# A change to a kernel

A Trainium2 kernel in raw Bass. Each change is traced through the code before it is run; then its result is given, and at the end why.

## The inputs

From the reference program:

~~~python
kernel_name = 'mk_cond_seq_d2_seqx_r2_331cf4'
~~~

The reference program's inputs, by name, type and shape:

~~~text
x: float32 [4, 1024, 512]
cond_1024: float32 [4, 512]
L0_cond_ln_g: float32 [512]
L0_cond_ln_b: float32 [512]
L0_cond_Wg: float32 [512, 512]
L0_cond_bg: float32 [512]
L0_cond_Wb: float32 [512, 512]
L0_cond_bb: float32 [512]
L0_cond_Wqkv: float32 [1536, 512]
L0_cond_bqkv: float32 [1536]
L0_cond_Wp: float32 [512, 512]
L0_cond_bp: float32 [512]
L0_cond_W1: float32 [2048, 512]
L0_cond_b1: float32 [2048]
L0_cond_W2: float32 [512, 2048]
L0_cond_b2: float32 [512]
L1_cond_g1: float32 [512]
L1_cond_w_ada1: float32 [1024, 512]
L1_cond_b_ada1: float32 [1024]
L1_cond_w_qkv: float32 [1536, 512]
L1_cond_b_qkv: float32 [1536]
L1_cond_w_proj: float32 [512, 512]
L1_cond_b_proj: float32 [512]
L1_cond_g2: float32 [512]
L1_cond_w_ada2: float32 [1024, 512]
L1_cond_b_ada2: float32 [1024]
L1_cond_w_fc1: float32 [2048, 512]
L1_cond_b_fc1: float32 [2048]
L1_cond_w_fc2: float32 [512, 2048]
L1_cond_b_fc2: float32 [512]
~~~

## The kernel

This version passes the check below. Parts that the changes do not touch are left out, as marked.

~~~python
from contextlib import ExitStack
from itertools import islice
import concourse.bass as bass
from concourse import mybir
FP32, BF16, F32R = mybir.dt.float32, mybir.dt.bfloat16, mybir.dt.float32r
ALU = mybir.AluOpType
ACT = mybir.ActivationFunctionType
AX = mybir.AxisListType
P = 128
B, T, D = 4, 1024, 512
H, HD = 16, 32
FF = 2048
TT = T // P
# ... lines 14 to 35 left out
VECTORS = [("ln_g", KC), ("ln_b", KC), ("bg", KC), ("bb", KC), ("g1", KC), ("g2", KC), ("b_ada1", 2 * KC), ("b_ada2", 2 * KC)]
ROW = {name: sum(n for _, n in VECTORS[:i]) for i, (name, _) in enumerate(VECTORS)}
ROWS = sum(n for _, n in VECTORS)
class Chain:
    def __init__(self, eng, sem, start=0, total=None):
        self.eng, self.sem, self.start, self.total, self.n = eng, sem, start, total, 0
    def mark(self, ins):
        self.n += 1
        return ins.then_inc(self.sem, 1)
    def wait(self):
        self.eng.wait_ge(self.sem, self.start + self.n)
    def wait_alone(self):
        self.wait()
# ... lines 49 to 68 left out
class Pending:
    mods = wq = dws = xq = dq_row = dq_col = w_hi = None
    shared = xv = tok = stage = att = w = wp = w1 = w2 = mod_r = x = b1 = b2 = stage_at = own_at = None
def prepare(nc, ins, mods, wq, dws):
    Pending.mods, Pending.wq, Pending.dws = mods, wq, dws
    Pending.xq = nc.dram_tensor("xq1", [B, P, TT, D], BF16).ap()
    Pending.dq_row = nc.dram_tensor("dq1_row", [B, T], FP32).ap()
    Pending.dq_col = nc.dram_tensor("dq1_col", [B, P, TT], FP32).ap()
    Pending.w_hi = nc.dram_tensor("w0_hi", [P, 6, T], FP32).ap()
class Attention:
# ... lines 79 to 101 left out
    def __init__(self, nc, ctx, sems, name, scale, out_scale, ident, stage, staged, values, tok, ps, prior=None):
# ... lines 103 to 155 left out
    def setup_pool(self, pool):
        ch = Chain(pool, self.s_set)
        def fill(ap, value):
            ch.mark(pool.memset(ap, value))
            ch.wait()
# ... lines 161 to 164 left out
        for u, sums in enumerate((3 * HD, 0)):
            for r in range(0, P, HD):
                if r != sums:
                    ch.mark(pool.affine_select(out=self.fold[:, u, 0:HD], in_=self.fold[:, u, 0:HD], compare_op=ALU.not_equal,
                                               fill=1.0, base=-r, pattern=[[-1, HD]], channel_multiplier=1))
                    ch.wait()
# ... lines 171 to 205 left out
    def run_sp(self, sp, b, late, after, extra=None, ready=None):
# ... lines 207 to 228 left out
    def sums(self, pool, N, M, j):
# ... lines 230 to 234 left out
        pair = pool.tensor_tensor(tile, self.key_tile(u, kt), self.key_tile(u, kt + 1), ALU.add)
        if kt + 2 < TT:
# ... lines 237 to 239 left out
            pool.tensor_tensor(tile, tile, self.key_tile(u, kt + 2), ALU.add).then_inc(self.s_sum, 1)
# ... lines 241 to 351 left out
    def warm(self, act, b):
        act.wait_ge(self.s_one, b)
        act.activation(self.one[:, :], self.ident[:, 0:1], ACT.Exp).then_inc(self.s_one, 1)
# ... lines 355 to 372 left out
    def reduce_chunk(self, dve, N, k, c):
        dve.wait_ge(self.s_mx, CHUNKS * N + c + 1)
        dve.reduce_max(self.mxs[:, k % 2, c:c + 1], self.mx[self.mx_ring[CHUNKS * k + c]], axis=AX.X).then_inc(self.s_mxr, 1)
    def m_parts(self, dve, N, j):
        dve.wait_ge(self.s_mxr, CHUNKS * (N + 1) + self.MX_CREDIT)
        m = self.mxs[:, j % 2, :].rearrange("p (t h) -> p t h", h=2)
        dve.tensor_reduce(self.mp[:, :, 0], m, AX.X, ALU.max, negate=True).then_inc(self.s_neg, 1)
        dve.tensor_reduce(self.mp[:, :, 1].bitcast(F32R), m, AX.X, ALU.max).then_inc(self.s_neg, 1)
        dve.wait_ge(self.s_mt, N + 1)
        dve.tensor_reduce(self.mh[:, 0:TT], m, AX.X, ALU.max, negate=True).then_inc(self.s_mhi, 1)
        dve.wait_ge(self.s_neg, 2 * (N + 1))
        dve.wait_ge(self.s_mhi, N + 1)
        with self.nc.allow_low_precision(reason="what fp32r leaves of an fp32 value fits fp32r"):
            dve.tensor_reduce(self.mh[:, TT:2 * TT], self.mp[:, :, :], AX.X, ALU.add).then_inc(self.s_mlo, 1)
    def divide(self, dve, U, u, n):
# ... lines 388 to 391 left out
        dve.scalar_tensor_tensor(self.tok[:, 4 * u:4 * u + 4, bass.ds(n * HD, HD)], o[:, :, 0:HD], self.out_scale,
                                 self.rec[:, u, :].rearrange("p (t a) -> p t a", a=1).broadcast_to([P, 4, HD]),
                                 ALU.mult, ALU.mult).then_inc(self.s_o, 1)
# ... lines 395 to 419 left out
def layer0(nc, ins, mod, x_in, x_out, ss1, ident, ps):
    ctx, sems = ExitStack(), Semaphores(nc)
    with ctx:
# ... lines 423 to 431 left out
        Pending.xv, h_lo = kept("xv", [P, TT, D], "h_lo", [P, TT, KC, P])
        Pending.tok, h_hi = kept("tok", [P, TT, D], "h_hi", [P, KC, T])
        xv, tok, h_lo, h_hi = Pending.xv[:, :, :], Pending.tok[:, :, :], h_lo[:, :, :, :], h_hi[:, :, :]
        Pending.stage_at = nc.sbuf_base
        stage = Pending.stage = [keep.enter_context(nc.sbuf_tensor(n, [P, KC, T], F32R)) for n in ("qh", "ql", "kh", "kl")]
        s_hi, s_lo = sem("hi"), sem("lo")
        att = Pending.att = Attention(nc, keep, sems, "a_", 1.0, float(D) ** -0.5, ident, stage, (s_hi, s_lo), xv, tok, ps)
# ... lines 439 to 455 left out
        am1 = sb("am1", [P, 5, TT], FP32)
# ... lines 457 to 461 left out
        mod_r = late[0][:, KC * D:(KC + 2) * D].rearrange("p (i d) -> p i d", i=2)
        bp = late[0][:, (KC + 2) * D:(KC + 3) * D]
        oT = late[1].rearrange("p (k t) -> p k t", k=KC)
        h1 = late[2].rearrange("p (t d) -> p t d", t=TT)
# ... lines 466 to 489 left out
        s_y, s_xb, s_h1 = sem("y"), sem("xb"), sem("h1")
        s_var1, s_sd1, s_zt, s_hb, s_x1, s_ss = (sem(n) for n in ("var1", "sd1_ok", "zt", "hb", "x1", "ss_ok"))
# ... lines 492 to 497 left out
        s_g1_in, s_sd2, s_v1, s_n1, s_n2 = (sem(n) for n in ("g1_in", "sd2", "v_next", "n1", "n2"))
        s_sc1, s_rnd1, s_q1, s_dq, s_qout = (sem(n) for n in ("sc1", "rnd1", "q1", "dq", "q1_out"))
        s_dqt, s_dqrow = sem("dq_t_ps"), sem("dq_row_ok")
        s_rr, s_xr, s_vl = sem("root_inv"), sem("x_rooted"), sem("v_last")
        tail_home = lambda b, t: ps[:, t, :] if t < 6 or b == B - 1 else xs[:, t, :]
        UN = 2 * KC
# ... lines 504 to 515 left out
        buf = lambda b: xs if b < B - 1 else xv
        g1 = att.sum[:, 2:4, :]
# ... lines 518 to 522 left out
        cut = lambda t, g: t[:, :, 0:2 * D].rearrange("p k (s q c) -> p k s q c", s=2, q=KC)[:, :, :, g, :]
# ... lines 524 to 553 left out
        with nc.Block() as block:
            @block.sync
            def _(sp):
# ... lines 557 to 586 left out
                def quantized(b):
# ... lines 588 to 594 left out
                    sp.dma_start(Pending.dq_col[b, :, :], am1[:, 4, :]).then_inc(s_qout, 16)
                    sp.wait_ge(s_dqrow, b + 1)
                    sp.dma_start(Pending.dq_row[b, :].rearrange("(t p) -> t p", p=P), dq_t).then_inc(s_qout, 16)
                def batch(b, last):
                    def late():
# ... lines 600 to 602 left out
                        sp.dma_start(h1, x_in[bass.ds(b * T, T), :].rearrange("(t p) d -> p t d", p=P)).then_inc(s_res, 16)
                        sp.dma_start(wp, ins["wpT"].rearrange("(k p) n -> p k n", p=P)).then_inc(s_late, 16)
                        sp.dma_start(mod_r.rearrange("p i d -> p (i d)"),
# ... lines 606 to 616 left out
                    if b:
                        sp.wait_ge(s_n2, TT * b)
# ... lines 619 to 631 left out
                    sp.wait_ge(att.s_pv, att.ROUNDS * H // 2 * (b + 1) + att.PV_CREDIT)
                    if last:
                        sp.wait_ge(s_qout, OUTS)
                        for j in range(2):
                            sp.dma_start(att.q[j][:, :].bitcast(BF16), Pending.xq[0, :, 4 * j:4 * j + 4, :].rearrange("p t d -> p (t d)")).then_inc(s_next, 16)
                    if not last:
                        for g in range(3):
                            load_hi(g)
                        weights(b + 1, (0, 1))
                    if b == 0:
                        sp.wait_ge(s_wout, 32)
                    sp.dma_start(g1.rearrange("p i d -> p (i d)"), rows(mods[1][b, :, :].rearrange("i d -> (i d)"), P)).then_inc(s_g1_in, 16)
                    if not last:
                        sp.wait_ge(s_wsum, done(b + 1) + 2)
                        weights(b + 1, (2, 3))
                    for t in range(TT):
                        sp.wait_ge(s_x1, TT * b + t + 1 + 1)
                        sp.dma_start(x_out[bass.ds(b * T + t * P, P), :], xs[:, t, :]).then_inc(s_store, 16)
                    if last:
                        quantized(b)
                sp.sem_inc(s_store, 16)
                batches(sp, first, batch)
                sp.wait_ge(s_store, 16 * TT * B + 16)
                sp.wait_ge(s_qout, OUTS * B)
                sp.wait_ge(s_next, 16 * 4)
            @block.gpsimd
            def _(pool):
                pool.memset(unit[:, :], 1.0).then_inc(s_unit, 1)
                pool.wait_ge(s_unit, 1)
                att.setup_pool(pool)
                def shift(b):
                    pool.wait_ge(s_g1_in, 16 * (b + 1))
                    for t in range(TT):
                        pool.wait_ge(s_n1, TT * (b + 1))
                        pool.tensor_tensor(buf(b)[:, t, :], buf(b)[:, t, :], g1[:, 1, :], ALU.add).then_inc(s_n2, 1)
                def batch(b, last):
                    if b:
                        shift(b - 1)
                    for n, j in enumerate(ORDER(b)) if b else ():
                        i, a, c, k, cols = PIECES[b][j]
                        pool.wait_ge(s_tern, done(b) + n + 1)
                        pool.dma_start(wq[TERNARY[i][0]][:, a:a + k, c:c + cols],
                                       ternary(b, j).rearrange("p (k n) -> p k n", k=k)).then_inc(s_wout, 16)
                    if b == 0:
                        pool.wait_ge(s_rowse, 1)
                        for i in range(2):
                            pool.dma_start(mods[i + 1].rearrange("b i (k p) -> (b i k) p", p=P),
                                           mod_t[2 * B * KC * i:2 * B * KC * (i + 1), :]).then_inc(s_wout, 16)
                    if b == 0:
                        pool.wait_ge(s_gout[2], 16)
                        pool.wait_ge(s_gout[3], 16)
                        pool.wait_ge(s_gout[KC], 32)
                    pool.wait_ge(s_vp, TT * (b + 1))
                    pool.memset(att.k[3][96:98, :].bitcast(FP32), 1.0).then_inc(s_ones, 1)
                    pool.wait_ge(s_ones, b + 1)
# ... lines 687 to 695 stand in the diff
            def _(pe):
                def front(b, prior):
                    for n, (c, k) in enumerate(HALVES):
                        if k == 0:
                            pe.wait_ge(s_z, TT * b + 4 * (c + 1))
                        if b == 0 and n == 4:
                            pe.wait_ge(s_mod0, 1)
                            pe.transpose(mod0_ps, mod_p[:, :], ident).then_inc(s_mt0, 1)
                            pe.wait_ge(s_unit, 1)
                            pe.wait_ge(s_cd, 1)
                            pe.matmul(cam_ps, unit[0:B, :], cam[:, 1:1 + B], start=True, stop=True).then_inc(s_cb, 1)
                        if b == 0 and n == 7:
                            pe.wait_ge(s_rows0, 1)
                        if prior is not None:
                            if n < 6:
                                pe.wait_ge(s_x1, TT * prior + n + 1 + 1)
                            else:
                                pe.wait_ge(s_h1, TT * prior + n + 1)
                        for i in range(4):
                            mm = pe.transpose(ps[:, n, i * P:(i + 1) * P], xn[:, 4 * c + i, k * P:(k + 1) * P], ident)
                        mm.then_inc(s_tr, 1)
                def token_scales(b):
                    pe.wait_ge(s_dq, b + 1)
                    pe.transpose(dq_ps, am1[:, 4, :], ident).then_inc(s_dqt, 1)
                def first(b):
                    pe.wait_ge(s_ct, 16)
                    for i, landed in enumerate((s_wg, s_wb)):
                        pe.wait_ge(landed, 16)
                        for k in range(KC):
                            mm = pe.matmul(gb_row_ps[:, i, :], cT[:, k, :], wgb[:, i, k, :], start=k == 0, stop=k == KC - 1)
                        mm.then_inc(s_gb, 1)
                    pe.wait_ge(s_small, 16 * (1 + len(VECTORS)))
                    pe.transpose(vec_ps, vrow, ident[0:ROWS, 0:ROWS]).then_inc(s_vt_ps, 1)
                    for i in range(2):
                        pe.wait_ge(s_gbc, i + 1)
                        for c in range(KC):
                            mm = pe.transpose(gb_ps[:, i, c, :], gb_rows[:, i, c * P:(c + 1) * P], ident[0:B, 0:B])
                    mm.then_inc(s_gbt, 1)
                    front(0, None)
                    pe.wait_ge(s_w, 16 * 3)
                    pe.wait_ge(att.s_set, att.SET)
                    att.credits_pe(pe)
                def batch(b, last):
                    def ready(g, i):
                        if b == 0:
                            pe.wait_ge((s_ghi, s_glo)[i], KC + 2 if g == KC else g + 1)
                        elif i == 0:
                            pe.wait_ge(s_gin[g], (32 if g == KC else 16) * b)
                    for v in range(2 * UN + TT):
                        g = min(v // 4, KC)
                        if v in (0, 2):
                            pe.wait_ge(s_trA, UN * b + KC * (v // 2 + 1))
                        if v == 0:
                            pe.wait_ge(s_trD, UN * b + 1)
                        if v % 4 == 0 and v <= 2 * UN:
# ... lines 751 to 821 left out
            def _(act):
# ... lines 823 to 864 left out
                def rounded(b, t):
                    act.activation(buf(b)[:, t, :], buf(b)[:, t, :], ACT.Identity, bias=MAGIC, scale=am1[:, 3, t:t + 1]).then_inc(s_rnd1, 1)
                def batch(b, last):
# ... lines 868 to 883 left out
                                rounded(b - 1, t)
                    for v, (m, c) in enumerate(UNITS):
                        act.wait_ge(s_qk, 2 * UN * b + v + 1)
                        if b and v in (1, 5):
                            act.wait_ge(s_x1, TT * b + 1 - (TT - 2 if v == 1 else 0))
                        hi = stage[0] if m < KC else stage[2]
                        act.activation(hi[:, m % KC, c * HALF:(c + 1) * HALF], ps[:, bank(v), :], ACT.Identity,
                                       bias=bqk[:, m:m + 1]).then_inc(s_hi, 1)
                        if b == 0 and v % 4 == 1:
                            split(v // 4 + 1)
                        if b and v == 0:
                            square(b - 1, TT - 3)
                            square(b - 1, TT - 2)
                        if b and v == 1:
                            square(b - 1, TT - 1)
                            root(b - 1)
                        unit_work(v)
                    for v in range(2 * UN, 2 * UN + TT):
                        unit_work(v)
                    att.m_row(act, H * b, 0, 1)
                    act.wait_ge(s_emb, 1)
                    act.wait_ge(s_qout, OUTS * b)
                    att.warm(act, b)
                    att.run_act(act, b, upper=lambda: act.wait_ge(s_wout, 16 * (2 + done(b + 1) - done(1))))
                    for n, (c, k) in enumerate(HALVES):
                        if k % 2 == 0:
                            act.wait_ge(s_op, UN * b + n + 1)
                            act.activation(oT[:, k, c * HALF:(c + 1) * HALF], ps[:, n, :], ACT.Copy).then_inc(s_opA, 1)
                    if not last:
                        roots(b + 1)
                    for t in range(TT + 5 if last else TT + 1):
                        if 1 <= t <= TT:
                            act.wait_ge(s_nm, TT * b + t)
                            act.activation(tail_home(b, t - 1), h1[:, t - 1, :], ACT.Identity, bias=nm[:, t - 1:t], scale=rs[1][:, t - 1:t]).then_inc(s_zt, 1)
                        if t < TT:
                            act.wait_ge(s_var1, TT * b + t + 1)
                            act.activation(sd[1][:, t:t + 1], mv[1][:, t, 1:2], ACT.Sqrt, bias=LN_EPS).then_inc(s_sd1, 1)
                        if 3 <= t < (TT + 3 if last else TT):
                            if not last:
                                act.wait_ge(s_wsum, done(b + 1) + (t - 2) // 2)
                            square(b, t - 3)
                            if last:
                                act.wait_ge(s_ss, TT * b + t - 2 + 1)
                                act.activation(r1[:, 0, t - 3:t - 2], ss1[:, TT * b + t - 3:TT * b + t - 2], ACT.Sqrt, bias=RMS_EPS, scale=1.0 / D).then_inc(s_sd2, 1)
                        if last and t >= 4 and t - 4 < TT:
                            act.wait_ge(s_rr, t - 3)
                            act.activation(ps[:, t - 4, :], xs[:, t - 4, :], ACT.Copy, scale=r1[:, 1, t - 4:t - 3]).then_inc(s_xr, 1)
                        if not last and t in (3, 5):
                            act.wait_ge(s_ss, TT * b + t - 2 + 1)
                            absolute(b + 1, (t - 3) // 2)
                        if not last and t == 6:
                            modulate(b + 1, range(2))
                    if not last:
                        modulate(b + 1, range(2, UN))
                        act.wait_ge(s_wsum, done(b + 1) + 2)
                    if last:
                        act.wait_ge(s_sc1, b + 1)
                        for t in range(TT):
                            rounded(b, t)
                act.sem_inc(s_ss, 1)
                batches(act, first, batch)
                act.wait_ge(s_ss, TT * B + 1)
            @block.vector
            def _(dve):
                FRONT, TAIL = TT + 1 + TT - 1 + 1, 3 * TT + TT + 2
                def stats(ch, t):
                    ch.mark(dve.bn_stats(st[:, t, :], xn[:, t, :]))
                def aggregate(ch):
                    ch.wait_alone()
                    for t in range(TT):
                        ins_ = dve.bn_aggr(mv[0][:, t, :], st[:, t, :])
                        if t < TT - 1:
                            ch.mark(ins_)
                    ins_.then_inc(s_var, 1)
                def normalize(ch, b):
                    dve.wait_ge(s_sd, b + 1)
                    dve.wait_ge(s_var, b + 1)
                    ch.mark(dve.reciprocal(rs[0][:, :], sd[0][:, :]))
                    ch.wait()
                    for t in range(TT):
                        dve.tensor_scalar(xn[:, t, :], xn[:, t, :], mv[0][:, t, 0:1], rs[0][:, t:t + 1],
                                          ALU.subtract, ALU.mult).then_inc(s_z, 1)
                    ch.close()
                def exact(b, k):
                    n = KC + k
                    dve.wait_ge(s_tr, UN * b + n + 1)
                    dve.tensor_scalar(ps[:, n, :], ps[:, n, :], mod_col(b, 0, k), mod_col(b, 1, k), ALU.mult, ALU.add).then_inc(s_trG, 1)
                def rest(b, n):
                    c, k = HALVES[n]
                    dve.wait_ge(s_trA, UN * b + n + 1)
                    if c == 0:
                        dve.wait_ge(s_trF, KC * b + k + 1)
                    dve.tensor_tensor(h_lo[:, 4 * c:4 * c + 4, k, :], ps[:, n, :].rearrange("p (t c) -> p t c", c=P),
                                      h_hi[:, k, c * HALF:(c + 1) * HALF].rearrange("p (t c) -> p t c", c=P),
                                      ALU.subtract).then_inc(s_trD, 1)
                def modulate(b, half):
                    for k in range(KC):
                        if half == 0:
                            exact(b, k)
                        rest(b, KC * half + k)
                def split(g):
                    if g < KC:
                        dve.wait_ge(s_ghi, g + 1)
                        dve.tensor_tensor(cut(w_lo, g), cut(w, g), group(g), ALU.subtract).then_inc(s_glo, 1)
                        return
                    for i in range(2):
                        dve.wait_ge(s_ghi, KC + i + 1)
                        dve.tensor_tensor(w_lo[:, 2 * i:2 * i + 2, 2 * D:3 * D], w[:, 2 * i:2 * i + 2, 2 * D:3 * D], value_hi(i),
                                          ALU.subtract).then_inc(s_glo, 1)
                def vectors(ch):
                    for i in range(2):
                        dve.wait_ge(s_gb, i + 1)
                        dve.tensor_copy(gb_rows[:, i, :], gb_row_ps[:, i, :]).then_inc(s_gbc, 1)
                    dve.wait_ge(s_small, 16 * (1 + len(VECTORS)))
                    ch.mark(dve.tensor_reduce(cam[:, 0:1], c4, AX.X, ALU.max, apply_absolute_value=True))
                    ch.wait()
                    dve.tensor_scalar(cam[:, 1:1 + B], ident[0:B, 0:B], cam[:, 0:1], None, ALU.mult).then_inc(s_cd, 1)
                    dve.wait_ge(s_vt_ps, 1)
                    ch.mark(dve.tensor_copy(vT[:, :], vec_ps))
# ... lines 1003 to 1005 left out
                def conditions(ch):
                    dve.wait_ge(s_cb, 1)
                    ch.mark(dve.tensor_scalar(cs[:, 0, :], cam_ps, Q_EPS, None, ALU.max))
                def condition_bits(ch):
                    ch.wait()
                    ch.mark(dve.reciprocal(cs[:, 1, :], cs[:, 0, :]))
                    ch.mark(dve.tensor_scalar(cs[:, 3, :], cs[:, 0, :], 1.0 / 127.0, None, ALU.mult))
                    ch.wait()
                    ch.mark(dve.tensor_scalar(cs[:, 2, :], cs[:, 1, :], 127.0, None, ALU.mult))
                    ch.wait()
                    ch.mark(dve.tensor_tensor(emb[:, 0, 0:KC, :], cT[:, :, :], along(2, KC), ALU.mult))
                    ch.wait()
                    ch.mark(dve.tensor_scalar(emb[:, 0, KC:2 * KC, :], emb[:, 0, 0:KC, :], MAGIC, None, ALU.add))
                    ch.wait()
                    ch.mark(dve.tensor_scalar(cqT[:, :, :], emb[:, 0, KC:2 * KC, :], MAGIC, None, ALU.subtract))
                def style(ch):
                    ch.wait()
                    dve.wait_ge(s_gbt, 1)
                    gam, bet = emb[:, 1, 0:KC, :], emb[:, 1, KC:2 * KC, :]
                    ch.mark(dve.tensor_tensor(gam, gb_ps[:, 0, :, :], across("bg"), ALU.add))
                    ch.mark(dve.tensor_tensor(bet, gb_ps[:, 1, :, :], across("bb"), ALU.add))
                    ch.wait()
                    ch.mark(dve.tensor_tensor(table(mod_p[:, :], 0), gam, across("ln_g"), ALU.mult))
                    ch.mark(dve.tensor_tensor(gam, gam, across("ln_b"), ALU.mult))
                    ch.wait()
                    dve.tensor_tensor(table(mod_p[:, :], 1), bet, gam, ALU.add).then_inc(s_mod0, 1)
                NEXT = 1 + TT + 2
                def inverse_roots(ch, b):
                    dve.wait_ge(s_sd2, b + 1)
                    ch.mark(dve.reciprocal(r1[:, 1, :], r1[:, 0, :]))
                    ch.wait()
                    dve.wait_ge(s_g1_in, 16 * (b + 1))
                def modulated(b, t):
                    dve.scalar_tensor_tensor(buf(b)[:, t, :], xs[:, t, :], r1[:, 1, t:t + 1], g1[:, 0, :], ALU.mult, ALU.mult).then_inc(s_n1, 1)
                def largest(ch, b, t):
                    dve.wait_ge(s_n2, TT * b + t + 1)
                    ch.mark(dve.tensor_reduce(am1[:, 0, t:t + 1], buf(b)[:, t, :], AX.X, ALU.max, apply_absolute_value=True))
                def scales(ch, b):
                    ch.wait()
                    if b:
                        dve.wait_ge(s_qout, OUTS * b)
                    ch.mark(dve.tensor_scalar(am1[:, 1, :], am1[:, 0, :], Q_EPS, None, ALU.max))
                    ch.wait()
                    ch.mark(dve.reciprocal(am1[:, 2, :], am1[:, 1, :]))
                    dve.tensor_scalar(am1[:, 4, :], am1[:, 1, :], dws[:, W_AT["qkv"]:W_AT["qkv"] + 1], 1.0 / 127.0, ALU.mult, ALU.mult).then_inc(s_dq, 1)
                    ch.wait()
                    dve.tensor_scalar(am1[:, 3, :], am1[:, 2, :], 127.0, None, ALU.mult).then_inc(s_sc1, 1)
# ... lines 1053 to 1063 left out
                def embeddings():
                    ch = Chain(dve, s_ve)
                    dve.wait_ge(s_emb, 1)
                    for i in range(2):
                        ch.mark(dve.tensor_scalar(cs[:, 4 + i, :], cs[:, 3, :], dws[:, i:i + 1], None, ALU.mult))
                    ch.wait()
                    for i in range(2):
                        ch.mark(dve.tensor_tensor(emb[:, i, :, :], emb_ps[:, i, :, :], along(4 + i, 2 * KC), ALU.mult))
                    ch.wait()
                    for i in range(2):
                        ch.mark(dve.tensor_tensor(emb[:, i, 0:KC, :], emb[:, i, 0:KC, :], across(f"b_ada{i + 1}"), ALU.add))
                    ch.wait()
                    for i in range(2):
                        t = mod_e[:, 2 * B * KC * i:2 * B * KC * (i + 1)]
                        ch.mark(dve.scalar_tensor_tensor(table(t, 0), emb[:, i, 0:KC, :], 1.0, across(f"g{i + 1}"), ALU.add, ALU.mult))
                        ch.mark(dve.tensor_tensor(table(t, 1), emb[:, i, KC:2 * KC, :], across(f"b_ada{i + 1}", KC, KC), ALU.add))
                    ch.wait()
# ... lines 1081 to 1102 left out
                def batch(b, last):
                    for v in range(2 * UN + TT):
                        if v < 2 * UN:
# ... lines 1106 to 1109 left out
                            dve.scalar_tensor_tensor(lo[:, m % KC, cols], ps[:, bank(v), :], bqk[:, m:m + 1],
                                                     hi[:, m % KC, cols], ALU.add, ALU.subtract).then_inc(s_lo, 1)
                        else:
                            t = v - 2 * UN
                            dve.wait_ge(s_vp, TT * b + t + 1)
                            dve.tensor_tensor(xv[:, t, :], ps[:, bank(v), :], bv[:, :], ALU.add).then_inc(s_val, 1)
# ... lines 1116 to 1119 left out
                        if v == INV_AT[b]:
                            dve.wait_ge(s_tot, b + 1)
                            for name in STREAMS[b]:
                                i = W_AT[name]
                                chw.mark(dve.tensor_scalar(dws[:, i:i + 1], total(i), 1.0 / (TERNARY[i][1] * P * TERNARY[i][2]),
                                                           Q_EPS, ALU.mult, ALU.max))
                                chw.wait()
                                dve.reciprocal(inv[:, i:i + 1], dws[:, i:i + 1]).then_inc(s_inv, 1)
                        if b:
                            if v == SD_AT:
                                chn = Chain(dve, s_v1, NEXT * (b - 1), NEXT)
                                inverse_roots(chn, b - 1)
                                dve.wait_ge(s_store, 16 * TT * b + 16)
                            if NORM_AT <= v < NORM_AT + TT // 2:
                                for t in (2 * (v - NORM_AT), 2 * (v - NORM_AT) + 1):
                                    modulated(b - 1, t)
                            if LARGEST_AT <= v < LARGEST_AT + TT:
                                largest(chn, b - 1, v - LARGEST_AT)
                            if v == SCALE_AT:
                                scales(chn, b - 1)
                                chn.close()
                            if BITS_AT <= v < BITS_AT + TT // 2:
                                for t in (2 * (v - BITS_AT), 2 * (v - BITS_AT) + 1):
                                    eight_bits(b - 1, t)
                            if v == DQROW_AT:
                                token_rows(b - 1)
                        if v in TERN_AT[b]:
                            n = TERN_AT[b].index(v)
                            j = ORDER(b)[n]
                            dve.wait_ge(s_wr, done(b) + n + 1)
                            if n:
                                dve.wait_ge(s_tern, done(b) + n)
                            if b and n == 2:
                                dve.wait_ge(s_wout, 16 * (2 + done(b) - done(1) + 2))
                            dve.tensor_scalar(piece(b, j), piece(b, j), MAGIC, 1.0, ALU.subtract, ALU.min).then_inc(s_clip, 1)
                            dve.wait_ge(s_clip, done(b) + n + 1)
                            dve.tensor_scalar(ternary(b, j), piece(b, j), -1.0, None, ALU.max).then_inc(s_tern, 1)
                        if b == 0 and v == MODE_AT:
                            embeddings()
                        if b == 0 and v == ROWSE_AT:
                            dve.wait_ge(s_mte, 1)
                            dve.wait_ge(s_mout, 16)
                            dve.tensor_copy(mod_t[:, :], mode_ps).then_inc(s_rowse, 1)
                    ch = Chain(dve, s_vf, FRONT * (b + 1), FRONT)
                    def spare(i):
                        if i == 0:
                            dve.wait_ge(s_res, 16 * (b + 1))
                            dve.wait_ge(s_late, 48 * (b + 1))
                            if not last:
                                dve.wait_ge(s_x, 16 * (b + 2))
                        if i < TT:
                            dve.tensor_tensor(h1[:, i, :], h1[:, i, :], bp, ALU.add).then_inc(s_xb, 1)
                            if not last:
                                stats(ch, i)
                        if i == TT and not last:
                            aggregate(ch)
                    att.run_dve(dve, b, spare)
                    for n, (c, k) in enumerate(HALVES):
                        if k % 2 == 1:
                            dve.wait_ge(s_op, UN * b + n + 1)
                            dve.tensor_copy(oT[:, k, c * HALF:(c + 1) * HALF], ps[:, n, :]).then_inc(s_opD, 1)
                    if not last:
                        normalize(ch, b + 1)
                    cht = Chain(dve, s_vt, TAIL * b, TAIL)
# ... lines 1184 to 1190 stand in the diff
                            dve.tensor_tensor(h1[:, t, :], ps[:, t, :], h1[:, t, :], ALU.add).then_inc(s_h1, 1)
                        if 1 <= t <= TT:
                            dve.wait_ge(s_sd1, TT * b + t)
                            cht.mark(dve.reciprocal(rs[1][:, t - 1:t], sd[1][:, t - 1:t]))
                            cht.wait()
                            dve.tensor_scalar(nm[:, t - 1:t], mv[1][:, t - 1, 0:1], rs[1][:, t - 1:t], -1.0, ALU.mult, ALU.mult).then_inc(s_nm, 1)
                        if last and t >= 4 and t - 4 < TT:
                            dve.wait_ge(s_sd2, b + t - 3)
                            dve.reciprocal(r1[:, 1, t - 4:t - 3], r1[:, 0, t - 4:t - 3]).then_inc(s_rr, 1)
                        if t >= TT and not last:
                            modulate(b + 1, t - TT)
                        if 2 <= t < TT + 2:
                            home = tail_home(b, t - 2)
                            dve.wait_ge(s_zt, TT * b + t - 1)
                            cht.mark(dve.tensor_tensor(home, home, mod_r[:, 0, :], ALU.mult))
                        if t < TT:
                            dve.wait_ge(s_h1, TT * b + t + 1)
                            cht.mark(dve.bn_stats(st1[:, t, :], h1[:, t, :]))
                        if t < TT + 2:
                            cht.wait_alone()
                        if t < TT:
                            dve.bn_aggr(mv[1][:, t, :], st1[:, t, :]).then_inc(s_var1, 1)
# ... lines 1213 to 1226 stand in the diff
                        token_rows(b)
                        for t in range(TT):
                            eight_bits(b, t)
                chw = Chain(dve, s_vw)
                batches(dve, first, batch)
        sems.clear()
def layer1a(nc, ins, mod, wq, dws, x_in, x_out, ss1, ss2, ident, identb, ps):
    ctx, sems = ExitStack(), Semaphores(nc)
    with ctx:
        sb = lambda n, s, d: ctx.enter_context(nc.sbuf_tensor("b_" + n, s, d))
        sem = lambda n: sems.new("b_" + n)
        xv, tok, stage, w, wp = Pending.xv, Pending.tok, Pending.stage, Pending.w, Pending.wp
        s_hi, s_lo = sem("hi"), sem("lo")
        att = Attention(nc, ctx, sems, "b_", float(HD) ** -0.5, 1.0, ident, stage, (s_hi, s_lo), xv, tok, ps, Pending.att)
        loaded = sb("loaded", [P, KC, 4 * D], BF16)
        xqT = sb("xqT", [P, KC, T], BF16)
        bqk = sb("bqk", [P, 2 * KC], FP32)
        am = sb("am", [P, 5, TT], FP32)
        dqc = sb("dqc", [P, TT], FP32)
        amx = sb("amx", [P, TT, 2], FP32)
        dqr = sb("dqr", [P, T], FP32)
        halves = tok[:, :, :].rearrange("p t d -> p (t d)").bitcast(BF16).rearrange("p (t two d) -> p t two d", t=TT, two=2)
        tokqT = halves[:, :, 1, :].rearrange("p t (k c) -> p k t c", k=KC)
        late = [t[:, :, :].bitcast(FP32).rearrange("p k t -> p (k t)") for t in stage]
        xq = late[2][:, 0:2 * T].bitcast(BF16).rearrange("p (t d) -> p t d", t=TT)
        xq = [xq[:, t, :] for t in range(TT)]
        bp = late[2][:, 3 * T:3 * T + D]
        s_w, s_late, s_bv = sem("bqk_in"), sem("late_in"), sem("bv_in")
        s_x, s_dqr, s_store = sem("x_in"), sem("dqr_in"), sem("store")
        s_res = [sem(f"res_in{i}") for i in range(4)]
        s_vt, s_sc, s_rnd, s_q = sem("v_tail"), sem("sc"), sem("rnd"), sem("q")
        s_whole, s_xb, s_ss = sem("whole"), sem("xb"), sem("ss_ok")
        s_next = sem("next_in")
        UN = 4 * KC
        KINDS = {"X": (KC, sem("xt"), sem("xtc")),
                 "QK": (UN, sem("qk"), sem("qf")),
                 "V": (TT, sem("vp"), sem("v_scaled")),
                 "T": (KC, sem("tt"), sem("ttc")),
                 "Y": (TT, sem("y"), sem("x2"))}
        s_vs, s_x2, s_qf = KINDS["V"][2], KINDS["Y"][2], KINDS["QK"][2]
        s_val = sem("val")
        first_xq = [att.q[t // 4][:, :].bitcast(BF16)[:, t % 4 * D:(t % 4 + 1) * D] for t in range(TT)]
        at = lambda name, shape, dtype, offset: nc.alloc_sbuf_tensor_at("b_" + name, shape, dtype, offset=offset)
        next_w1 = Pending.w1 = at("next_w1", [P, KC, FF], BF16, Pending.stage_at)
        next_w2 = Pending.w2 = at("next_w2", [P, FC, D], BF16, Pending.stage_at + 2 * KC * FF)
        next_mod = Pending.mod_r = at("next_mod", [P, B, 2, D], FP32, Pending.stage_at + 2 * KC * FF + 2 * FC * D)
        next_x = Pending.x = at("next_x", [P, B * TT, D], FP32, Pending.stage_at + 2 * KC * FF + 2 * FC * D + 4 * B * 2 * D)
        next_b1 = Pending.b1 = at("next_b1", [P, FF], FP32, Pending.own_at)
        next_b2 = Pending.b2 = at("next_b2", [P, D], FP32, Pending.own_at + 4 * FF)
        bv = late[2][:, 3 * T + D:3 * T + 2 * D]
        tokq = [att.vx[1][:, :, :].rearrange("p t d -> p (t d)").bitcast(BF16)] + [halves[:, t, 0, :] for t in range(TT - 1)]
        xres = att.p[:, 4:8, :].rearrange("p a (h n) -> p (a h) n", h=2)
        def qf(v):
            if v < EARLY:
                return late[v % 4 // 2][:, 3 * T + v % 2 * HALF:3 * T + (v % 2 + 1) * HALF]
# ... lines 1282 to 1286 left out
        FIRST = [("X", n) for n in range(KC)] + [("QK", n) for n in range(EARLY)] + [("V", n) for n in range(EARLY_V)]
# ... lines 1288 to 1293 left out
        def products(nxt, tail):
            X, QK, V = [("X", n) for n in range(KC)], [("QK", n) for n in range(UN)], [("V", n) for n in range(TT)]
            T_, Y = [("T", n) for n in range(KC)], [("Y", n) for n in range(TT)]
            both = lambda a, b: [one for pair in zip(a, b) for one in pair]
            if not tail:
                order = X + QK[:EARLY] + both(V, QK[EARLY:])
# ... lines 1300 to 1320 left out
        with nc.Block() as block:
# ... lines 1322 to 1377 left out
            def _(pool):
# ... lines 1379 to 1381 left out
                def work(order, nxt, tail):
                    def biases(some):
                        pool.wait_ge(s_bv, 16 * (nxt + 1))
                        for t in some:
                            pool.wait_ge(s_vs, TT * nxt + t + 1)
                            pool.tensor_tensor(xv[:, t, :], xv[:, t, :], bv, ALU.add).then_inc(s_val, 1)
# ... lines 1388 to 1401 left out
                    for t in range(TT):
                        if t % 2 == 0:
                            pool.wait_ge(s_res[t // 2], 16 * (tail + 1))
                        pool.tensor_tensor(xres[:, t, :], xres[:, t, :], bp, ALU.add).then_inc(s_xb, 1)
# ... lines 1406 to 1412 left out
            def _(pe):
                att.credits_pe(pe)
                def product(kind, n, out, nxt, tail):
                    if kind in "XT":
                        src = tokq if kind == "T" else xq if nxt else first_xq
                        if kind == "X" and n == 0 and nxt:
# ... lines 1419 to 1423 left out
                    else:
                        if n == 0:
                            pe.wait_ge(KINDS["T" if kind == "Y" else "X"][2], KC * ((tail if kind == "Y" else nxt) + 1))
# ... lines 1427 to 1471 left out
            def _(act):
                att.credits_act(act)
                act.sem_inc(s_ss, 1)
                att.warm(act, 0)
# ... lines 1476 to 1478 left out
                def transposed(kind, n, out, nxt, tail):
                    act.wait_ge(KINDS[kind][1], count(kind, n, nxt, tail))
                    if kind == "X":
# ... lines 1482 to 1485 left out
                def scaled(n, out, nxt, tail):
# ... lines 1487 to 1491 left out
                    act.activation(xv[:, n, :], out, ACT.Copy, scale=dqc[:, n:n + 1]).then_inc(s_vs, 1)
# ... lines 1493 to 1524 left out
                def attend(b, last):
                    def extra(n, s):
                        if last:
                            return
                        if n == 14 and s >= 4:
                            transposed("X", s - 4, ps[:, 3 + (s - 4) % 3, :], b + 1, None)
# ... lines 1531 to 1541 left out
            def _(dve):
                SCT = 2 * TT + 1 + 3
                def scales(ch):
                    ch.wait()
                    ch.mark(dve.tensor_scalar(am[:, 1, :], am[:, 0, :], Q_EPS, None, ALU.max))
                    ch.wait()
                    ch.mark(dve.reciprocal(am[:, 2, :], am[:, 1, :]))
                    ch.mark(dve.tensor_scalar(am[:, 4, :], am[:, 1, :], dws[:, W_AT["proj"]:W_AT["proj"] + 1], 1.0 / 127.0, ALU.mult, ALU.mult))
                    ch.wait()
                    dve.tensor_scalar(am[:, 3, :], am[:, 2, :], 127.0, None, ALU.mult).then_inc(s_sc, 1)
# ... lines 1552 to 1556 left out
                def largest(ch, t, part):
                    cols = slice(0, 12 * HD) if part == 0 else slice(12 * HD, D)
                    ch.mark(dve.tensor_reduce(amx[:, t, part:part + 1], tok[:, t, cols], AX.X, ALU.max, apply_absolute_value=True))
                def dequantized(kind, n, out, nxt, tail):
                    dve.wait_ge(KINDS[kind][1], count(kind, n, nxt, tail))
                    if kind == "QK":
# ... lines 1563 to 1568 left out
                        ins_ = dve.tensor_tensor(qf(n), out, dqr[:, c * HALF:(c + 1) * HALF], ALU.mult)
                    else:
                        dve.wait_ge(s_xb, TT * tail + n + 1 + 1)
                        ins_ = dve.scalar_tensor_tensor(xres[:, n, :], out, am[:, 4, n:n + 1], xres[:, n, :], ALU.mult, ALU.add)
                    ins_.then_inc(KINDS[kind][2], 1)
                def low(v, nxt):
                    dve.wait_ge(s_hi, UN * nxt + v + 1)
                    hi, lo = parts(v)
                    dve.scalar_tensor_tensor(lo, qf(v), bqk[:, UNITS[v][0]:UNITS[v][0] + 1], hi,
                                             ALU.add, ALU.subtract).then_inc(s_lo, 1)
                tails = {}
                def attend(b, last):
                    tails["chain"] = cht = Chain(dve, s_vt, SCT * b, SCT)
                    def extra(n, s):
                        if n == 14 and 2 <= s < 6:
                            if s == 2:
                                dve.wait_ge(att.s_o, 2 * (H * b + 12) + 2)
                            for t in (2 * s - 4, 2 * s - 3):
                                largest(cht, t, 0)
# ... lines 1588 to 1596 left out
                def work(order, nxt, tail):
                    if tail is not None:
                        cht = tails["chain"]
                        dve.wait_ge(att.s_o, 2 * H * (tail + 1) + 2)
                        for t in range(TT):
                            largest(cht, t, 1)
                        cht.wait()
                        cht.mark(dve.tensor_reduce(am[:, 0, :], amx[:, :, :], AX.X, ALU.max))
# ... lines 1605 to 1626 left out
def layer1b(nc, ins, mod, wq, dws, x_in, out, ss2, identb, ps):
# ... lines 1628 to 1632 left out
    with ctx:
# ... lines 1634 to 1638 left out
        w1, w2, mod_r, x, b1, b2 = Pending.w1, Pending.w2, Pending.mod_r, Pending.x, Pending.b1, Pending.b2
# ... lines 1640 to 1679 left out
        with nc.Block() as block:
            @block.sync
            def _(sp):
                for b in range(1, B):
                    sp.dma_start(x[:, TT * b:TT * (b + 1), :], x_in[b * T:(b + 1) * T, :].rearrange("(t p) d -> p t d", p=P)).then_inc(s_x[b], 16)
                    sp.dma_start(mod_r[:, b, :, :].rearrange("p i d -> p (i d)"),
# ... lines 1686 to 1693 left out
            mt = lambda n, i: mod_r[:, bass.ds(n // TT, 1), i, :].rearrange("p a d -> p (a d)")
            @block.gpsimd
            def _(pool):
# ... lines 1697 to 1699 left out
                def modulate(n, r):
                    pool.wait_ge(s_xn, n + 1)
                    pool.tensor_tensor(tk[:, r % 2, :], tk[:, r % 2, :], mt(n, 0), ALU.mult).then_inc(s_xm, 1)
                def shift(n, r):
                    pool.wait_ge(s_xm, n + 1)
                    pool.tensor_tensor(tk[:, r % 2, :], tk[:, r % 2, :], mt(n, 1), ALU.add).then_inc(s_xs, 1)
                def bias(n, r):
                    pool.tensor_tensor(xt(n), xt(n), b2[:, :], ALU.add).then_inc(s_xb, 1)
# ... lines 1708 to 1779 left out
            def _(dve):
                dve.tensor_scalar(ms[:, :], ss2, 1.0 / D, RMS_EPS, ALU.mult, ALU.add).then_inc(s_ms, 1)
# ... lines 1782 to 1784 left out
                for i, name in enumerate(("fc1", "fc2")):
                    dve.tensor_scalar(wsc[:, i:i + 1], dws[:, W_AT[name]:W_AT[name] + 1], 1.0 / 127.0, None, ALU.mult).then_inc(s_wsc, 1)
# ... lines 1787 to 1791 left out
                def maximum(i):
                    def stage(n, r):
# ... lines 1794 to 1797 left out
                        dve.tensor_reduce(col(i, 0, n), (tk[:, r % 2, :] if i == 0 else h[:, r, :]), AX.X, ALU.max,
                                          apply_absolute_value=True).then_inc(s_v[i], 1)
                    return stage
                def clipped(i):
                    def stage(n, r):
                        done(i, n, 1)
                        dve.tensor_scalar(col(i, 1, n), col(i, 0, n), Q_EPS, 1.0 / 127.0, ALU.max, ALU.mult).then_inc(s_v[i], 1)
# ... lines 1805 to 1810 left out
                def factor(i):
                    def stage(n, r):
                        done(i, n, 1)
                        dve.tensor_scalar(col(i, 3, n), col(i, 0, n), Q_EPS, wsc[:, i:i + 1], ALU.max, ALU.mult).then_inc(s_f[i], 1)
# ... lines 1815 to 1818 left out
                def hidden(c):
                    def stage(n, r):
# ... lines 1821 to 1825 left out
                        dve.scalar_tensor_tensor(h[:, r, cols], f1[:, 2 * c:2 * c + 2, :].rearrange("p a n -> p (a n)"),
                                                 col(0, 3, n), b1[:, cols], ALU.mult, ALU.add).then_inc(s_h, 1)
# ... lines 1828 to 1831 left out
                def residual(n, r):
# ... lines 1833 to 1835 left out
                    dve.scalar_tensor_tensor(xt(n), f2, col(1, 3, n), xt(n), ALU.mult, ALU.add).then_inc(s_o, 1)
# ... lines 1837 to 1863 left out
        ps = ctx.enter_context(nc.psum_tensor("ps", [P, 8, HALF], FP32))
# ... lines 1865 to 1867 left out
def kernel(**inputs):
# ... lines 1869 to 1883 left out
    arrays |= {n: a[l1 + n] for n in ("g1", "g2", "b_ada1", "b_ada2", "b_proj", "b_fc1", "b_fc2")}
# ... lines 1885 to 1887 left out
    ins = {n: nc.dram_tensor("in_" + n, v.shape, mybir.dt.from_np(v.dtype), kind="ExternalInput").ap()
# ... lines 1889 to 1893 left out
~~~

## The check

Each version is built for the chip and then run in the instruction-level simulator with its race detector on. The run must end, and the outputs must be finite and agree with the reference within bounds. A version can fail by a data race, a semaphore race, a deadlock, NaN or inf, wrong values, a read of memory that it has not written, or a refusal by the build. The simulator fills memory that was never written with NaN and refuses most reads of bytes that still belong to an earlier tile.

## Change 1, to the kernel above

~~~diff
--- before.py
+++ after.py
@@ -687,9 +687,13 @@
                     pool.wait_ge(s_val, TT * (b + 1))
                     att.run_pool(pool, b)
                     pool.wait_ge(s_late, 48 * (b + 1))
-                    for t in range(TT):
-                        pool.wait_ge(s_zt, TT * b + t + 1)
-                        pool.tensor_tensor(h1[:, t, :], h1[:, t, :], mod_r[:, 1, :], ALU.add).then_inc(s_hb, 1)
+                    for t in range(TT + 5 if last else TT):
+                        if t >= 5:
+                            pool.wait_ge(s_n1, TT * b + t - 4)
+                            pool.tensor_tensor(xv[:, t - 5, :], xv[:, t - 5, :], g1[:, 1, :], ALU.add).then_inc(s_n2, 1)
+                        if t < TT:
+                            pool.wait_ge(s_zt, TT * b + t + 1)
+                            pool.tensor_tensor(h1[:, t, :], h1[:, t, :], mod_r[:, 1, :], ALU.add).then_inc(s_hb, 1)
                 batches(pool, lambda b: None, batch)
                 pool.wait_ge(s_wout, 16 * (2 + done(B) - done(1)))
             @block.tensor
@@ -1184,7 +1188,7 @@
                     chl = Chain(dve, s_vl)
                     if last:
                         dve.wait_ge(s_g1_in, 16 * (b + 1))
-                    for t in range(TT + 5 if last else TT + 2):
+                    for t in range(TT + 6 if last else TT + 2):
                         if t < TT:
                             dve.wait_ge(s_y, TT * b + t + 1)
                             dve.wait_ge(s_xb, TT * b + t + 1)
@@ -1213,14 +1217,11 @@
                         if 2 <= t < TT + 2:
                             dve.wait_ge(s_hb, TT * b + t - 1)
                             dve.tensor_tensor(xs[:, t - 2, :], home, h1[:, t - 2, :], ALU.add).then_inc(s_x1, 1)
-                        if last and t >= 5:
-                            u = t - 5
-                            dve.wait_ge(s_xr, u + 1)
-                            chl.mark(dve.tensor_tensor(ps[:, u, :], ps[:, u, :], g1[:, 0, :], ALU.mult))
-                            chl.wait()
-                            chl.mark(dve.tensor_tensor(xv[:, u, :], ps[:, u, :], g1[:, 1, :], ALU.add))
-                            chl.wait()
-                            chl.mark(dve.tensor_reduce(am1[:, 0, u:u + 1], xv[:, u, :], AX.X, ALU.max, apply_absolute_value=True))
+                        if last and 5 <= t < TT + 5:
+                            dve.wait_ge(s_xr, t - 4)
+                            dve.tensor_tensor(xv[:, t - 5, :], ps[:, t - 5, :], g1[:, 0, :], ALU.mult).then_inc(s_n1, 1)
+                        if last and t >= 6:
+                            largest(chl, b, t - 6)
                     cht.close()
                     if last:
                         scales(chl, b)
~~~

### Trace

1. The diff, in order.
 - Pool tail of `batch`: trips go from TT=8 to 13 when `last`. For t>=5 it waits on `s_n1`, adds `g1[:, 1, :]` to `xv[:, t-5, :]` and increments `s_n2`. The h1 add is now guarded by `t < TT`.
 - DVE tail loop: 13 trips become 14 when `last`.
 - DVE last-batch block: the multiply now goes from `ps[:, u, :]` straight into `xv` and increments `s_n1`. The DVE add and two `chl.wait()` go, and the reduce becomes `largest(chl, b, t - 6)`, one trip later.

2. Semaphore bases, with B=4, TT=8 and last b=3. Batches 1 to 3 each run `modulated(b - 1, t)` eight times, so `s_n1` reaches 24 before the tail. `shift(b - 1)` adds eight to `s_n2` at the head of the same Pool batches, so `s_n2` is also 24. The last batch has no later batch to shift it. Pool t=5 waits `s_n1` >= 24+5-4 = 25, which is DVE's first new increment. Pool t=12 waits 32, the eighth. `largest(chl, 3, 0)` waits `s_n2` >= 25 and `largest(chl, 3, 7)` waits 32. All bases agree.

3. Can the Pool's wait at t=5, ahead of its h1 add for t=5, close a cycle? DVE trip 5 needs `s_zt` >= 28 and `s_hb` >= 28, that is Pool t=0 to 3, which are free of the new wait. It then needs `s_xr` >= 1. ACT trip 4 gives that after `s_rr` >= 1, from DVE trip 4, where `s_sd2` >= b+1 comes from ACT trip 3. ACT trip 3 squares row 0, whose `s_x1` comes from DVE trip 2. So DVE trip 5 reaches `s_n1`=25 and Pool t=5 proceeds.

4. Middle trips. DVE trip 6 needs `s_hb` >= 29 (Pool t=4, unaffected), then `s_xr` >= 2 from ACT trip 5, raises `s_n1` to 26, then in `largest(..., 0)` waits `s_n2` >= 25. Pool t=5 raises 25 before it waits for `s_zt` >= 30, so it does not depend on that trip. DVE trip 7 needs `s_hb` >= 30, Pool t=5's h1 add. That needs `s_zt`=30 from ACT trip 6, which needs `s_nm`=30 from early in DVE trip 6. That is already issued. Pool t=6 needs `s_n1`=26, already raised in DVE trip 6.

5. Last trips. DVE trip 9 needs `s_hb` >= 32, Pool t=7, which needs `s_n1` >= 27 (DVE trip 7) and `s_zt` >= 32 (ACT trip 8, after `s_nm` in DVE trip 8). Pool t=8 to 12 do only the xv add, paced by `s_n1` 28 to 32 from DVE trips 8 to 12. DVE trip 12 takes `s_xr` >= 8 from ACT trip 11; ACT's loop runs t up to 12, and t-4 reaches 7 at t=11, with `s_rr` >= 8 from DVE trip 11. DVE trip 13 only runs `largest(..., 7)`: every other branch is bounded (`t < TT`, `t <= TT`, `t < TT + 2`, `t - 4 < TT`, `t < TT + 5`) or needs `not last`. No cycle is found, and no index leaves 0..7.

6. Does the Pool read `g1` before its load has landed? The last batch has no `pool.wait_ge(s_g1_in, ...)` of its own. DVE does `dve.wait_ge(s_g1_in, 16 * (b + 1))` before the tail loop, and its multiply carrying `s_n1` issues after that. The Pool's wait on `s_n1` therefore follows the landed DMA through DVE. The load waits on `att.s_pv`, and nothing printed in the tail rewrites `g1`.

7. xv ordering. DVE writes `xv[u]`, with the increment attached to that instruction; the Trainium skill's PSUM page says engine-attached updates fire on completion. Pool then reads and writes `xv[u]` in place, and DVE reduces it only after `s_n2`. On DVE, the multiply for u and the reduce for u-1 in the same trip touch different rows. On Pool, neighbouring instructions touch different xv rows or h1, so its unsynchronised cores have no shared bytes. ACT's `rounded` waits `s_sc1`, which follows `scales`, whose first `ch.wait()` covers all eight marked reduces.

8. Did the removed `chl.wait()` lines guard anything still present? They ordered ps write to add, and add to reduce. The ps write is gone, and the add to reduce order is now `s_n2`. Chain `chl` starts at 0 with no total; eight marks instead of 24 make `scales` wait on 8, and `s_vl` has no other printed waiter. `cht` marks are untouched, so TAIL holds.

9. PSUM. DVE reads bank u after `s_xr` >= u+1, while ACT may be writing bank u+1 or later: different banks. The next printed PE use, `token_scales`, waits `s_dq`, raised after the largest of row 7, hence after `s_n2`=32, `s_n1`=32 and the last bank read. So whichever bank `dq_ps` occupies, these reads come first.

10. Operand legality. The multiply has one PSUM and one SBUF input into SBUF; the PSUM page allows at most one tensor input from PSUM. The Pool add is all SBUF, and the GPSIMD page's ban concerns PSUM only. The line giving xv's dtype is left out. `layer1a` adds `bv` to the same `Pending.xv` in place on Pool, so that operand form is already built. If xv is a rounded dtype, the product would be rounded once more before the add, small against an int8 quantisation.

11. Other `s_n1`/`s_n2` waiters: `sp.wait_ge(s_n2, TT * b)`, `shift` and `largest(chn, b - 1, v - LARGEST_AT)` use values at or below 24 for b=3, reached before the new increments. Each semaphore has one incrementing engine, and its final value is consumed by a wait inside the block before `sems.clear()`.

12. Weighing: no fault follows from the printed lines. The riskiest access is the Pool's read of `g1[:, 1, :]` without its own load wait, closed by `dve.wait_ge(s_g1_in, 16 * (b + 1))` ahead of the `s_n1` increments. Residual doubt is xv's hidden dtype. The expectation is that the version passes.

Verdict before the run: it passes the check (chance of passing: 88 in 100).

### Result

The version deadlocked.

~~~text
DeadlockException: Deadlock detected!
simulate(): machine quiescent with 48 timeline(s) still parked — deadlock:
  core 0 I-15242: parked on SemWait { wait: SyncWait { sync_type: semaphore, id: 146, ant_name: Some("a_nm"), wait_mode: sem_ge_imm, wait_value: Some(8), wait_reg: None }, receive_overhead_ns: 8 }
  core 0 I-1597: parked on SemWait { wait: SyncWait { sync_type: semaphore, id: 210, ant_name: Some("a_n1"), wait_mode: sem_ge_imm, wait_value: Some(1), wait_reg: None }, receive_overhead_ns: 35 }
[cut]
~~~

## Trying a fix

The visible waits are `a_nm` >= 8 and `a_n1` >= 1; the rest of the message is cut. With TT = 8, value 1 is `TT * b + t - 4` at b=0, t=5, on Pool in batch 0. The change's `if t >= 5:` lacks `last`, so ordinary batches take it at t=5 to 7. `s_n1` first rises when DVE runs `modulated(0, t)` in batch 1. Pool never issues its sixth h1 add, so DVE trip 7 lacks `s_hb` >= 6 and never reaches trip 8, which gives the eighth `s_nm`; ACT waits for it at t=8. A repair must confine the wait and xv add to the last batch and keep the h1 adds in every batch. The guard does both; raising the threshold would break the row offset.

~~~diff
--- before.py
+++ after.py
@@ -689,5 +689,5 @@
                     pool.wait_ge(s_late, 48 * (b + 1))
                     for t in range(TT + 5 if last else TT):
-                        if t >= 5:
+                        if last and t >= 5:
                             pool.wait_ge(s_n1, TT * b + t - 4)
                             pool.tensor_tensor(xv[:, t - 5, :], xv[:, t - 5, :], g1[:, 1, :], ALU.add).then_inc(s_n2, 1)
~~~

Batches 0 to 2 regain their plain h1 loop, so `s_hb` reaches eight per batch and `s_n1` and `s_n2` are both 24 before the last tail. There Pool waits for 25 to 32, each raised by DVE trips 5 to 12 before the matching `largest`. Each of these `s_n1` increments can be issued without the h1 adds that Pool's wait for it holds back, so no cycle remains in the printed lines. The last tail was never reached; a race or left-out use there is the remaining risk, judged small. Chance of passing: 91 in 100.

The patched version passed the check.

The pass confirms that confining the wait and the xv add to the last batch ends the deadlock, and that the last tail, now reached, passes too; the patched version was not run on a chip. The patch cures the fault. It keeps every part the change set out to add, gives up no overlap in the last batch, and adds no order. No other printed loop shows the same slip.

## Why change 1 failed

A wait placed in front of work must be met by an increment that can be issued without that work. The rule comes from the code and the message. Before the change this Pool loop waited only on `s_zt`, in every batch. A chip would likely hang too (not run): these waits cannot be met, and the Trainium skill's page on debugging hangs lists unsatisfiable waits as a cause.

The trace in hindsight. Step 2 fixed b = 3 and every later step kept it, so no step ran the new Pool loop for batch 0. Step 1 had already written "For t>=5 it waits on `s_n1`" with no condition on `last`. The trace then treated the guard as if the range bound `TT + 5 if last else TT` kept earlier batches out.

Step 2's total of 24 for `s_n2` is also false for the failing version: the unguarded block would add three per earlier batch, nine more, had the run got that far. Step 11's claim that the new increments come after the `s_n2` waits fails for the same reason. Its claim that a wait consumes the final value fails for `s_n2` too: that value would be 24 + 9 + 8 = 41, and the largest printed wait is for 32. Step 5's "No cycle is found" holds only for batch 3, where the counts in steps 3 to 5 are right, except that step 4's 25 for `s_n2` rests on the false 24.

With nine more, the waits for 25 to 32 in `largest` would already be met, so the add-to-reduce order that steps 7 and 8 rest on `s_n2` would not hold either. Step 12's "no fault follows from the printed lines" is false. In the patched version both totals are 24, and the run showed no second fault.

To carry over. When a loop runs longer only in the last batch and gains a block guarded by the trip number, run that guard with the first batch's range too. There, check that each new wait has an increment that can be issued without the work it blocks.
